# A change to a kernel

A Trainium2 kernel in raw Bass. Each change is traced through the code before it is run; then its result is given, and at the end why.

## The inputs

The reference program's inputs, by name, type and shape:

~~~text
x: float32 [32, 56, 128]
ctx_1024: float32 [32, 1500, 128]
L0_xattn_gamma: float32 [128]
L0_xattn_beta: float32 [128]
L1_xattn_Wqkv: float32 [128, 384]
L1_xattn_bqkv: float32 [384]
L1_xattn_Wos: float32 [128, 128]
L1_xattn_bos: float32 [128]
L1_xattn_Wq: float32 [128, 128]
L1_xattn_bq: float32 [128]
L1_xattn_Wkv: float32 [128, 256]
L1_xattn_bkv: float32 [256]
L1_xattn_Woc: float32 [128, 128]
L1_xattn_boc: float32 [128]
L1_xattn_W1: float32 [128, 512]
L1_xattn_b1: float32 [512]
L1_xattn_W2: float32 [512, 128]
L1_xattn_b2: float32 [128]
L2_xattn_Wq: float32 [128, 128]
L2_xattn_bq: float32 [128]
L2_xattn_Wk: float32 [128, 128]
L2_xattn_bk: float32 [128]
L2_xattn_Wv: float32 [128, 128]
L2_xattn_bv: float32 [128]
L2_xattn_W1: float32 [128, 128]
L2_xattn_b1: float32 [128]
L2_xattn_W2: float32 [128, 128]
L2_xattn_b2: float32 [128]
L2_xattn_W3: float32 [128, 128]
L2_xattn_b3: float32 [128]
L2_xattn_gamma: float32 [1]
L3_xattn_ln1_g: float32 [128]
L3_xattn_ln1_b: float32 [128]
L3_xattn_ln2_g: float32 [128]
L3_xattn_ln2_b: float32 [128]
L3_xattn_ln3_g: float32 [128]
L3_xattn_ln3_b: float32 [128]
L3_xattn_a1_wq: float32 [128, 128]
L3_xattn_a1_wk: float32 [128, 128]
L3_xattn_a1_wv: float32 [128, 128]
L3_xattn_a1_wo: float32 [128, 128]
L3_xattn_a1_bo: float32 [128]
L3_xattn_a2_wq: float32 [128, 128]
L3_xattn_a2_wk: float32 [128, 128]
L3_xattn_a2_wv: float32 [128, 128]
L3_xattn_a2_wo: float32 [128, 128]
L3_xattn_a2_bo: float32 [128]
L3_xattn_ff_w1: float32 [128, 1024]
L3_xattn_ff_b1: float32 [1024]
L3_xattn_ff_w2: float32 [512, 128]
L3_xattn_ff_b2: float32 [128]
L3_xattn_d_q1: float32 [1]
L3_xattn_d_k1: float32 [1]
L3_xattn_d_v1: float32 [1]
L3_xattn_d_w1: float32 [1]
L3_xattn_d_q2: float32 [1]
L3_xattn_d_k2: float32 [1]
L3_xattn_d_v2: float32 [1]
L3_xattn_d_w2: float32 [1]
~~~

## The kernel

This version passes the check below. Parts that the changes do not touch are left out, as marked.

~~~python
from contextlib import ExitStack
import concourse.bass as bass
from concourse import mybir
ALU = mybir.AluOpType
ACT = mybir.ActivationFunctionType
AX = mybir.AxisListType
F32 = mybir.dt.float32
F16 = mybir.dt.float16
BF16 = mybir.dt.bfloat16
B, NQ, NK, D = 32, 56, 1500, 128
H, DH = 16, 8
TOK = B * NQ
CH = 448
NCH = TOK // CH
KP, NJ = 125, 12
HQ = H * NQ
NT = HQ // 128
BANK = 512
# ... lines 19 to 35 left out
def sweep(engine, step, lag, buffers=2, aside=None, total=B):
# ... lines 37 to 47 left out
def memory(nc, ctx, tag):
    def sb(name, shape, dt=F32):
        return ctx.enter_context(nc.sbuf_tensor(tag + name, shape, dt))
    def ps(name, shape, dt=F32):
        return ctx.enter_context(nc.psum_tensor(tag + name, shape, dt))
# ... lines 53 to 63 left out
        sb, ps, sem = memory(nc, ctx, tag)
# ... lines 65 to 71 left out
class FirstPair:
    def __init__(self, nc, ctx, tag, ctx_in, ctx_turned):
        sb, ps, sem = memory(nc, ctx, tag)
        self.ctx_in, self.ctx_turned = ctx_in, ctx_turned
        self.ct = [sb(f"ct{p}", [128, 2, NK]) for p in range(2)]
        self.cn = [sb(f"cn{p}", [KP, 2, NJ, D]) for p in range(2)]
# ... lines 78 to 84 left out
    def load_rows(self, sp):
        for b in range(2):
            rows = self.ctx_in[b:b + 1].rearrange("o (p j) d -> (o p) j d", j=NJ)
            for lo, hi in CN_PARTS:
                sp.dma_start(self.cn[0][lo:hi, b, :, :], rows[lo:hi]).then_inc(self.cn_loaded[0], 16)
def weight_loads(m, w):
# ... lines 91 to 129 left out
    for k, name in enumerate(("L2_xattn_b1", "L2_xattn_b2", "L2_xattn_b3")):
# ... lines 131 to 134 left out
    for k, name in enumerate(("d_q1", "d_k1", "d_v1", "d_w1", "d_q2", "d_k2", "d_v2", "d_w2")):
# ... lines 136 to 139 left out
def load_phase(nc, m, w):
    with ExitStack() as ctx:
        sb, ps, sem = memory(nc, ctx, "load_")
# ... lines 143 to 147 left out
        first, turned, copied, clipped, exped, small = (
            sem(s) for s in ("first", "turned", "copied", "clipped", "exped", "small"))
        with nc.Block() as block:
            @block.sync
            def _(sp):
                sp.dma_start(m.ident[:, :], w["ident"]).then_inc(first, 16)
                sp.dma_start(xn[:, :, :], w["x"].rearrange("b q d -> (b q) d").rearrange("(t p) d -> p t d", p=128)
                             ).then_inc(first, 16)
                for k, name in enumerate(("Wq", "Wv", "W1", "W2", "W3")):
                    sp.dma_start(raw[:, k, :], w["L2_xattn_" + name]).then_inc(first, 16)
# ... lines 158 to 167 left out
            def _(pe):
                pe.wait_ge(first, 16 * 7)
# ... lines 170 to 201 left out
def linear_attention(nc, m, w, ctx_in, ctx_turned):
    with ExitStack() as ctx:
        sb, ps, sem = memory(nc, ctx, "l0_")
        cn = [sb(f"cn{r}", [KP, NJ, D]) for r in range(4)]
        neg = [sb(f"neg{p}", [KP, NJ, D]) for p in range(2)]
        phi = [sb(f"phi{p}", [KP, NJ, D]) for p in range(2)]
        half, quarter = sb("half", [KP, NJ // 2, D]), sb("quarter", [KP, NJ // 4, D])
# ... lines 209 to 226 left out
        with nc.Block() as block:
            @block.sync
            def _(sp):
                def step(n, r, live):
# ... lines 231 to 234 left out
                    rows = ctx_in[bass.ds(n, 1)].rearrange("o (p j) d -> (o p) j d", j=NJ)
# ... lines 236 to 255 left out
            def _(pe):
                pe.wait_ge(ones_set, 1)
                def step(n, r, live):
                    p = r % 2
                    if live(0):
                        pe.wait_ge(ctx_loaded[r], transfers(n, r, len(CN_PARTS), 4))
                        for j in range(NJ):
# ... lines 263 to 268 left out
                    if live(2):
# ... lines 270 to 272 left out
                        for j in range(NJ):
                            pe.matmul(kvp[:, p, 0:D], phi[p][:, j, :], cn[(r - 2) % 4][:, j, :],
                                      start=j == 0, stop=j == NJ - 1)
# ... lines 276 to 350 left out
    def __init__(self, sb, sem, tag, x, out, eps, gain=None, bias=None):
# ... lines 352 to 360 left out
def norm_pe(pe, m, nm, bank, x_ready):
# ... lines 362 to 364 left out
    for c in range(NCH):
        pe.wait_ge(nm.squared, c + 1)
        pe.matmul(bank[32 * c:32 * c + 32, 4, 0:CH], m.mean[:, 0:32], nm.square[:, cols(c)], start=True, stop=True,
                  tile_position=(0, 32 * c)).then_inc(nm.var_ready, 1)
    pe.wait_ge(nm.inverted, 1)
    for c in range(NCH):
        pe.matmul(bank[:, 4 + c, 0:CH], m.pick[32 * c:32 * c + 32, :], nm.rstd[32 * c:32 * c + 32, :],
                  start=True, stop=True, tile_position=(32 * c, 0)).then_inc(nm.spread, 1)
# ... lines 373 to 402 left out
        sb, ps, sem = memory(nc, ctx, "t0_")
        bank = ps("bank", [128, 8, BANK])
# ... lines 405 to 447 left out
def self_attention(nc, m):
    with ExitStack() as ctx:
        sb, ps, sem = memory(nc, ctx, "s1_")
# ... lines 451 to 467 left out
        names = ("set_once", "q_copied", "h_doubled", "k_spread", "s_done", "top_ready", "s_shifted", "exped",
                 "summed", "inverted", "p_ready", "p_turned", "p_copied", "v_done", "v_ready", "o_done", "o_out")
        (set_once, q_copied, h_doubled, k_spread, s_done, top_ready, s_shifted, exped,
# ... lines 471 to 482 left out
        with nc.Block() as block:
# ... lines 484 to 498 left out
            def _(pe):
                def step(n, p, live):
                    if live(0):
# ... lines 502 to 505 left out
                        for a in range(2):
                            for b in range(2):
                                last = pe.matmul(sp_[64 * b:64 * b + 64, 2 * p + a, 0:HALF * NQ],
                                                 ql[p][:, 64 * b:64 * b + 64],
                                                 kb[p][:, b, HALF * NQ * a:HALF * NQ * (a + 1)],
                                                 start=True, stop=True, tile_position=(0, 64 * b))
# ... lines 512 to 528 left out
                    if live(2):
# ... lines 530 to 533 left out
                        for b in range(2):
                            for a in range(2):
                                for g in range(4):
                                    last = pe.matmul(op[32 * g:32 * g + 32, NQ * b:NQ * b + NQ],
                                                     vs[p][:, b, a, 32 * g:32 * g + 32],
                                                     pt[p][:, 2 * g + a, 64 * b:64 * b + NQ],
                                                     start=a == 0, stop=a == 1, tile_position=(0, 32 * g),
# ... lines 541 to 572 left out
            def _(dve):
                def shift(n, p, live):
# ... lines 575 to 577 left out
                    dve.tensor_reduce(top[:, :].rearrange("p (a h) -> p a h", a=2), banks(p), AX.X, ALU.max,
                                      negate=True).then_inc(top_ready, 1)
                    dve.wait_ge(top_ready, n + 1)
# ... lines 581 to 594 left out
                def weights(n, p, live):
                    dve.wait_ge(exped, n + 1)
                    dve.reduce_sum(total[:, :], heads(e[p][:, :]), axis=AX.X).then_inc(summed, 1)
# ... lines 598 to 617 left out
def quantised_self_attention(nc, m):
    with ExitStack() as ctx:
        sb, ps, sem = memory(nc, ctx, "s3_")
# ... lines 621 to 651 left out
        with nc.Block() as block:
# ... lines 653 to 669 left out
            def _(pe):
                def step(n, p, live):
                    if live(0):
# ... lines 673 to 676 left out
                        for a in range(2):
                            for b in range(2):
                                last = pe.matmul(sp_[64 * b:64 * b + 64, 2 * p + a, 0:HALF * NQ],
                                                 ql[p][:, 64 * b:64 * b + 64],
                                                 kb[p][:, b, HALF * NQ * a:HALF * NQ * (a + 1)],
                                                 start=True, stop=True, tile_position=(0, 64 * b))
# ... lines 683 to 698 left out
                    if live(2):
# ... lines 700 to 703 left out
                        for b in range(2):
                            for a in range(2):
                                for g in range(4):
                                    last = pe.matmul(op[32 * g:32 * g + 32, NQ * b:NQ * b + NQ],
                                                     vs[p][:, b, a, 32 * g:32 * g + 32],
                                                     pt[p][:, 2 * g + a, 64 * b:64 * b + NQ],
                                                     start=a == 0, stop=a == 1, tile_position=(0, 32 * g),
# ... lines 711 to 745 left out
            def _(dve):
                def step(n, p, live):
                    if live(0):
                        dve.wait_ge(exped, n + 1)
                        dve.reduce_sum(total[:, :], heads(e[p][:, :]), axis=AX.X).then_inc(summed, 1)
# ... lines 751 to 789 left out
def tokens_l1_cross(nc, m, first_c1):
    with ExitStack() as ctx:
        sb, ps, sem = memory(nc, ctx, "t1_")
        bank = ps("bank", [128, 8, BANK])
# ... lines 794 to 797 left out
        with nc.Block() as block:
# ... lines 799 to 802 left out
            def _(dve):
                dve.reduce_sum(m.l2bs[:, :], m.l2b[:, :], axis=AX.X).then_inc(small, 1)
# ... lines 805 to 824 left out
            def _(act):
                act.wait_ge(small, 7)
                norm_act(act, m, n2, bank)
                for c in range(NCH):
                    act.wait_ge(qh_done, c + 1)
                    act.activation(m.qh[:, cols(c)], bank[:, c, 0:CH], ACT.Identity, bias=m.bq[:, 0:1]
# ... lines 831 to 836 left out
                                       bias=m.bqm[:, g:g + 1], scale=m.mask_rows[:, 2:3]).then_inc(qs_high, 1)
            @block.tensor
            def _(pe):
                for c in range(NCH):
                    pe.matmul(bank[:, 4 + c, 0:CH], m.wos[:, :], m.att[:, cols(c)], start=True, stop=True
                              ).then_inc(o_done, 1)
                norm_pe(pe, m, n2, bank, x_ready)
                for c in range(NCH):
                    pe.wait_ge(n2.normed, c + 1)
                    pe.matmul(bank[:, c, 0:CH], m.wq[:, :], m.h[:, cols(c)], start=True, stop=True
                              ).then_inc(qh_done, 1)
                for g in range(4):
                    for c in range(NCH):
                        i = g * NCH + c
                        if i >= 4:
                            pe.wait_ge(qs_low, i - 3)
                        pe.matmul(bank[:, 4 + i % 4, 0:CH], m.wqs[:, g, :], m.h[:, cols(c)], start=True, stop=True
                                  ).then_inc(qs_done, 1)
def cross_attention(nc, m, ctx_turned, first_c1):
    with ExitStack() as ctx:
        sb, ps, sem = memory(nc, ctx, "c1_")
        pair = lambda name, shape, d=F32: [sb(f"{name}{p}", shape, d) for p in range(2)]
        W = NK + 4
        GROUP = 3
        ct, ctx_loaded = first_c1.ct, first_c1.ct_loaded
        kh, kl = pair("kh", [128, W], F16), pair("kl", [128, W], F16)
        ks = pair("ks", [128, 4, W], F16)
        vx = pair("vx", [KP, NJ, 8, 32])
        qh = pair("qb", [128, HQ], F16)
        qs = pair("qs", [128, HQ // 2], F16)
        e = sb("e", [KP, 2 * GROUP, HQ])
        kf = sb("kf", [128, 3, 500])
        topt = sb("topt", [NT, 128], F16)
        part = sb("part", [128, NT, 3])
        top = sb("top", [128, NT])
        masked = sb("masked", [128, 3, NQ])
        stp = ps("stp", [128, 4, BANK])
        mxp = ps("mxp", [128, 2, BANK])
        pvp = ps("pvp", [128, BANK])
        pp = ps("pp", [128, BANK])
        stacked = [sem(f"stacked{p}") for p in range(2)]
        names = ("set_once", "k_done", "k_evicted", "k_high", "k_low", "v_done", "v_laid", "qh_spread",
                 "qs_spread", "piece_done", "piece_max", "top_ready", "top_turned", "top_copied", "shift_laid", "scored", "exped",
                 "weighed", "o_masked", "o_out")
        (set_once, k_done, k_evicted, k_high, k_low, v_done, v_laid, qh_spread,
         qs_spread, piece_done, piece_max, top_ready, top_turned, top_copied, shift_laid, scored, exped,
         weighed, o_masked, o_out) = (sem(s) for s in names)
        PAIRED = [((t, k), (t + 4, k)) for t in range(3) for k in range(3)] + [((3, 0), (3, 1)), ((3, 2),)]
        PIECES = len(PAIRED)
        K_SLOTS, V_SLOTS = (2, 3, 5), (6, 8, 9)
        SCORE_AT = 2
        WEIGH_AT = {7: (2, 0), 10: (2, 1), 1: (3, 2), 4: (3, 3)}
        GATHER_AT = 5
        SETS = 6
        ones_set = sem("ones_set")
        beat = sem("beat")
        with nc.Block() as block:
            @block.sync
            def _(sp):
                sp.wait_ge(set_once, SETS)
                def load(n, p):
                    sp.dma_start(ct[p][:, :], ctx_turned[bass.ds(n, 1)].rearrange("o d k -> (o d) k")
                                 ).then_inc(ctx_loaded[p], 16)
                def step(n, p, live):
                    if live(0) and live(2):
                        sp.wait_ge(v_done, 3 * n - 3)
                        load(n, p)
                    if live(1):
# ... lines 905 to 907 left out
                        if live(3):
                            wait_apart(sp, scored, NJ * (n - 2), beat)
                        sp.wait_ge(k_high, 3 * n)
                        for at in (0, 16):
                            for half in (0, 64):
                                for g in range(4):
                                    sp.dma_start(ks[r][half + at:half + at + 16, g, 0:NK],
                                                 kh[r][half + 16 * g:half + 16 * g + 16, 0:NK]
                                                 ).then_inc(stacked[r], 16)
                        sp.wait_ge(k_low, 3 * n)
                        for half in (0, 64):
                            for g in range(4):
                                sp.dma_start(ks[r][half + 48:half + 64, g, 0:NK],
                                             kl[r][half + 16 * g:half + 16 * g + 16, 0:NK]
                                             ).then_inc(stacked[r], 16)
                sweep(sp, step, 1)
            @block.gpsimd
            def _(pool):
                for p in range(2):
                    pool.memset(kh[p][:, NK:W], 0.0).then_inc(set_once, 1)
                    pool.memset(vx[p][:, :, 0:4, 3 * DH:32], 1.0).then_inc(set_once, 1)
                    pool.memset(vx[p][:, :, 4:8, DH:32], 1.0).then_inc(set_once, 1)
                def spread_queries(a, p, live):
                    if live(2):
                        pool.wait_ge(shift_laid, 2 * a)
                    if live(3):
                        pool.wait_ge(scored, NJ * (a - 1))
                    pool.tensor_tensor(qs[p][:, :].rearrange("p (g h q) -> p g h q", g=4, h=2),
                                       m.qst[:, :, tokens(a)].rearrange("p g (o q) -> p g o q", o=1)
                                       .to_broadcast([128, 4, 2, NQ]),
                                       m.mask_rows[:, 0:2].rearrange("p (o h u) -> p o h u", o=1, u=1)
                                       .to_broadcast([128, 4, 2, NQ]), ALU.mult).then_inc(qs_spread, 1)
                def split_keys(n, p, k, live):
                    c = slice(500 * k, 500 * k + 500)
                    if k == 0 and live(2):
                        pool.wait_ge(stacked[p], transfers(n - 2, p, 24))
                        pool.wait_ge(piece_max, PIECES * (n - 1))
                    wait_apart(pool, k_evicted, 3 * n + k + 1, beat)
                    pool.tensor_scalar(kh[p][:, c], kf[:, k, :], 1.0, 0.0, ALU.mult, ALU.add).then_inc(k_high, 1)
                    pool.wait_ge(k_high, 3 * n + k + 1)
                    pool.tensor_tensor(kl[p][:, c], kf[:, k, :], kh[p][:, c], ALU.subtract).then_inc(k_low, 1)
                def lay_shift(a, p, more):
                    def product(row, at, t, tiles, c, width):
                        return pool.tensor_tensor(
                            qs[p][row:row + NT, at:at + tiles * width].rearrange("p (t c) -> p t c", t=tiles),
                            topt[:, c:c + width].rearrange("p (o c) -> p o c", o=1).to_broadcast([NT, tiles, width]),
                            m.ident[0:NT, t:t + tiles].rearrange("p (t o) -> p t o", o=1)
                            .to_broadcast([NT, tiles, width]), ALU.mult)
                    pool.wait_ge(qs_spread, a + 1)
                    if more:
                        pool.wait_ge(k_low, 3 * a + 6)
                    pool.wait_ge(top_copied, a + 1)
                    product(32, 0, 0, 3, 0, 128)
                    product(32, 384, 3, 1, 0, 64).then_inc(shift_laid, 1)
                    pool.wait_ge(shift_laid, 2 * a + 1)
                    product(96, 0, 3, 1, 64, 64)
                    product(96, 64, 4, 3, 0, 128).then_inc(shift_laid, 1)
                def step(n, p, live):
                    if live(1):
                        spread_queries(n - 1, 1 - p, live)
                    if live(0):
                        if live(2):
                            pool.wait_ge(shift_laid, 2 * n - 2)
                            pool.wait_ge(piece_max, PIECES * (n - 1))
                        pool.tensor_tensor(qh[p][:, :].rearrange("p (h q) -> p h q", h=H),
                                           m.qh[:, tokens(n)].rearrange("p (o q) -> p o q", o=1)
                                           .to_broadcast([128, H, NQ]),
                                           m.mask_head[:, :].rearrange("p (h o) -> p h o", o=1)
                                           .to_broadcast([128, H, NQ]), ALU.mult).then_inc(qh_spread, 1)
                        for k in range(3):
                            split_keys(n, p, k, live)
                    if live(1):
                        lay_shift(n - 1, 1 - p, live(0))
                sweep(pool, step, 1)
            @block.tensor
            def _(pe):
                def project_k(n, p, k, live):
                    if k == 0:
                        pe.wait_ge(ctx_loaded[p], transfers(n, p))
                        if live(2):
                            pe.wait_ge(v_laid, 3 * n - 3)
                            pe.wait_ge(top_copied, n - 1)
                        elif live(1):
                            pe.wait_ge(k_evicted, 3 * n)
                    else:
                        pe.wait_ge(k_evicted, 3 * n + k)
                    pe.matmul(pp[:, 0:500], m.wkv[:, 0:D], ct[p][:, 500 * k:500 * k + 500], start=True, stop=True
                              ).then_inc(k_done, 1)
                def project_v(a, p, k, more):
                    if k:
                        pe.wait_ge(v_laid, 3 * a + k)
                    elif more:
                        pe.wait_ge(k_evicted, 3 * a + 6)
                    else:
                        pe.wait_ge(k_evicted, 3 * a + 3)
                    for c in range(4):
                        j = 4 * k + c
                        last = pe.matmul(pp[0:KP, 128 * c:128 * c + 128], ct[p][:, KP * j:KP * j + KP],
                                         m.wkv[:, D:2 * D], start=True, stop=True)
                    last.then_inc(v_done, 1)
                def pieces(a, p, s, first):
                    if s == 0:
                        pe.wait_ge(k_high, 3 * a + 3)
                        pe.wait_ge(qh_spread, a + 1)
                    if s or not first:
                        pe.wait_ge(piece_max, PIECES * a + s)
                    for i, (t, k) in enumerate(PAIRED[s]):
                        c = 500 * k
                        if t == 3:
                            last = pe.matmul(mxp[:, i, 0:500], qh[p][:, 128 * t:128 * t + 128], kh[p][:, c:c + 500],
                                             start=True, stop=True)
                        else:
                            r = 64 * i
                            last = pe.matmul(mxp[:, i, 0:500], qh[p][r:r + 64, 128 * t:128 * t + 128],
                                             kh[p][r:r + 64, c:c + 500], start=True, stop=True, tile_position=(r, 0))
                    last.then_inc(piece_done, 1)
                def score(a, p, j, first):
                    if j == 0:
                        if first:
                            pe.wait_ge(set_once, SETS)
                            pe.wait_ge(ones_set, 2)
                        pe.wait_ge(stacked[p], transfers(a, p, 24))
                        pe.wait_ge(qs_spread, a + 1)
                        pe.wait_ge(shift_laid, 2 * a + 2)
                    if j >= 2 or not first:
                        pe.wait_ge(exped, NJ * a + j - 1)
                    for g in range(4):
                        for half in range(2):
                            r = 64 * half
                            last = pe.matmul(stp[:, 2 * (j % 2) + half, 112 * g:112 * g + 112],
                                             ks[p][r:r + 64, g, KP * j:KP * j + 128],
                                             qs[p][r:r + 64, 112 * g:112 * g + 112], start=True, stop=True,
                                             tile_position=(r, 0))
                    last.then_inc(scored, 1)
                def weigh(a, p, k, first):
                    pe.wait_ge(exped, NJ * a + GROUP * (k + 1))
                    if k == 0:
                        pe.wait_ge(v_laid, 3 * a + 3)
                        if not first:
                            pe.wait_ge(o_masked, 2 * a)
                    for j in range(GROUP * k, GROUP * (k + 1)):
                        for g in range(8):
                            q = 32 * (g % 4)
                            h, width, c = (3 * g, 3 * NQ, 0) if g < 4 else (8 + g, NQ, 3 * NQ)
                            last = pe.matmul(pvp[q:q + 32, c:c + width], vx[p][:, j, g, :],
                                             e[:, j % (2 * GROUP), NQ * h:NQ * h + width], start=(j == 0 and g < 4),
                                             stop=j == NJ - 1, tile_position=(0, q), skip_group_check=True)
                        last.then_inc(weighed, 1)
                def step(n, p, live):
                    for s in range(NJ):
# ... lines 1058 to 1065 left out
                        if live(1) and s < PIECES:
# ... lines 1067 to 1069 left out
                        if s < SCORE_AT and live(3):
                            score(n - 3, 1 - p, NJ + s - SCORE_AT, False)
                        if live(1) and s == NJ - 1:
                            pe.wait_ge(top_ready, n)
                            pe.wait_ge(v_laid, 3 * n)
                            pe.transpose(pp[0:NT, 0:128], top[:, :], m.ident[:, :]).then_inc(top_turned, 1)
                sweep(pe, step, 3)
            @block.scalar
            def _(act):
                def exponentials(a, j, later):
                    act.wait_ge(scored, NJ * a + j + 1)
                    if j >= 2 * GROUP or later:
                        act.wait_ge(weighed, NJ * a + j + 1 - 2 * GROUP)
# ... lines 1083 to 1085 left out
                def step(n, p, live):
                    for j in range(NJ):
# ... lines 1088 to 1094 left out
                        if live(1) and j in V_SLOTS:
                            a, r, k = n - 1, 1 - p, V_SLOTS.index(j)
                            if k == 0 and not live(2):
                                act.wait_ge(set_once, SETS)
                            act.wait_ge(v_done, 3 * a + k + 1)
                            if k == 0 and live(3):
                                act.wait_ge(weighed, NJ * (n - 2))
                            v = pp[0:KP, 0:512].rearrange("p (j c) -> p j c", j=4)
                            act.activation(vx[r][:, 4 * k:4 * k + 4, 0:4, 0:24],
                                           v[:, :, 0:96].rearrange("p j (g c) -> p j g c", g=4), ACT.Copy)
                            act.activation(vx[r][:, 4 * k:4 * k + 4, 4:8, 0:DH],
                                           v[:, :, 96:128].rearrange("p j (g c) -> p j g c", g=4), ACT.Copy
                                           ).then_inc(v_laid, 1)
                        if j >= SCORE_AT and live(2):
                            exponentials(n - 2, j - SCORE_AT, live(3))
                        if j < SCORE_AT and live(3):
                            exponentials(n - 3, NJ + j - SCORE_AT, True)
                sweep(act, step, 3)
            @block.vector
            def _(dve):
                for p in range(2):
                    dve.memset(ks[p][:, :, :], 1.0).then_inc(ones_set, 1)
                def gather(a, live3):
                    dve.wait_ge(weighed, NJ * (a + 1))
                    if live3:
                        dve.wait_ge(o_out, a)
                    dve.tensor_tensor(masked[:, :, :], pvp[:, 0:3 * NQ].rearrange("p (h q) -> p h q", h=3),
                                      m.mask_triple[:, :].rearrange("p (h o) -> p h o", o=1)
                                      .to_broadcast([128, 3, NQ]), ALU.mult).then_inc(o_masked, 1)
                    dve.tensor_copy(m.rb[:, tokens(a)], pvp[:, 3 * NQ:4 * NQ]).then_inc(o_masked, 1)
                    dve.wait_ge(o_masked, 2 * a + 1)
                    dve.reduce_sum(m.ra[:, tokens(a)], masked[:, :, :].rearrange("p h q -> p q h"), axis=AX.X
                                   ).then_inc(o_out, 1)
                def piece_maxima(a, s, first):
                    dve.wait_ge(piece_done, PIECES * a + s + 1)
                    if s == 0 and not first:
                        dve.wait_ge(top_ready, a)
                    t, k = PAIRED[s][0]
                    if t < 3:
                        dve.reduce_max(part[:, t:t + 5:4, k:k + 1], mxp[:, 0:2, 0:500], axis=AX.X).then_inc(piece_max, 1)
                    else:
                        width = len(PAIRED[s])
                        dve.reduce_max(part[:, t, k:k + width], mxp[:, 0:width, 0:500], axis=AX.X
                                       ).then_inc(piece_max, 1)
                def step(n, p, live):
                    for j in range(NJ):
                        if j == GATHER_AT and live(3):
                            gather(n - 3, live(4))
                        if live(1) and j == NJ - 1:
                            dve.wait_ge(top_turned, n)
                            if live(2):
                                dve.wait_ge(shift_laid, 2 * n - 2)
                            dve.tensor_copy(topt[:, :], pp[0:NT, 0:128]).then_inc(top_copied, 1)
                        if live(1) and j < PIECES:
                            piece_maxima(n - 1, j, not live(2))
                        if live(1) and j == PIECES - 1:
                            dve.wait_ge(piece_max, PIECES * n)
                            if live(2):
                                dve.wait_ge(top_turned, n - 1)
                            dve.tensor_reduce(top[:, :], part[:, :, :], AX.X, ALU.max, negate=True
                                              ).then_inc(top_ready, 1)
                sweep(dve, step, 3)
def tokens_l1_l2(nc, m, first_f2):
    with ExitStack() as ctx:
        sb, ps, sem = memory(nc, ctx, "t2_")
        bank = ps("bank", [128, 8, BANK])
        inv = sb("inv", [128, CH])
        boc = sb("boc", [128, 1])
        hid = sb("hid", [128, 4, CH])
        n3 = Norm(sb, sem, "n3", m.x, m.h, m.eps6)
        bias_done, bias_out, sums_done, inverted, spread, scaled, o_done, x_ready = (
            sem(s) for s in ("bias_done", "bias_out", "sums_done", "inverted", "spread", "scaled", "o_done", "x_ready"))
        up_done, hid_ready, down_done, y_ready, q_done, q_out, qk_done, qk_out = (
            sem(s) for s in ("up_done", "hid_ready", "down_done", "y_ready", "q_done", "q_out", "qk_done", "qk_out"))
        NU = NCH * NF
        with nc.Block() as block:
            @block.sync
            def _(sp):
                first_f2.load_turned(sp)
                first_f2.load_rows(sp)
            @block.vector
            def _(dve):
                dve.wait_ge(bias_done, 1)
                dve.tensor_tensor(boc[:, :], bank[:, 7, 0:1], m.boc[:, :], ALU.add).then_inc(bias_out, 1)
                dve.wait_ge(sums_done, 1)
                dve.reciprocal(inv[:, :], bank[:, 0, 0:CH]).then_inc(inverted, 1)
                for c in range(NCH):
                    for k, part in enumerate((m.ra, m.rb)):
                        dve.wait_ge(spread, 2 * c + k + 1)
                        dve.tensor_tensor(part[:, cols(c)], part[:, cols(c)], bank[:, 4 * k + c, 0:CH], ALU.mult
                                          ).then_inc(scaled, 1)
# ... lines 1186 to 1213 left out
            def _(pe):
                pe.matmul(bank[:, 7, 0:1], m.woca[:, :], m.bva[:, :], start=True, stop=False)
                pe.matmul(bank[:, 7, 0:1], m.wocb[:, :], m.bvb[:, :], start=False, stop=True).then_inc(bias_done, 1)
                for k, part in enumerate((m.ra, m.rb)):
                    for c in range(NCH):
                        last = pe.matmul(bank[32 * c:32 * c + 32, 0, 0:CH], m.den_rows[:, 32 * k:32 * k + 32],
                                         part[:, cols(c)], start=k == 0, stop=k == 1, tile_position=(0, 32 * c))
                last.then_inc(sums_done, 1)
                pe.wait_ge(inverted, 1)
                for c in range(NCH):
                    for k in range(2):
                        pe.matmul(bank[:, 4 * k + c, 0:CH], m.den_cols[32 * c:32 * c + 32, 128 * k:128 * k + 128],
                                  inv[32 * c:32 * c + 32, :], start=True, stop=True, tile_position=(32 * c, 0)
# ... lines 1227 to 1265 left out
def full_attention(nc, m, ctx_in, ctx_turned, first_f2):
    with ExitStack() as ctx:
        sb, ps, sem = memory(nc, ctx, "f2_")
        pair = lambda name, shape, d=F32: [sb(f"{name}{p}", shape, d) for p in range(2)]
        ROWS = 128
# ... lines 1271 to 1275 left out
        part = sb("part", [ROWS, 4])
# ... lines 1277 to 1282 left out
        pt = pair("pt", [KP, NJ, ROWS])
# ... lines 1284 to 1289 left out
        names = ("set_once", "q_copied", "bk_done", "s_done", "max_ready", "top_ready", "shift_ready",
                 "exped", "summed", "inverted", "p_turned", "p_copied", "o_done", "o_copied", "o_turned", "o_out")
        (set_once, q_copied, bk_done, s_done, max_ready, top_ready, shift_ready,
# ... lines 1293 to 1298 left out
        with nc.Block() as block:
            @block.sync
            def _(sp):
                def step(n, p, live):
# ... lines 1303 to 1308 left out
                    if live(2):
                        if live(3):
                            sp.wait_ge(o_done, n - 2)
                        for b in range(2):
                            rows = ctx_in[bass.ds(2 * (n - 1) + b, 1)].rearrange("o (p j) d -> (o p) j d", j=NJ)
# ... lines 1314 to 1321 left out
            def _(pe):
# ... lines 1323 to 1332 left out
                def step(n, p, live):
                    if live(0):
# ... lines 1335 to 1340 left out
                        for k in range(3):
                            if live(1):
                                pe.wait_ge(exped, 3 * n - 2 + k)
                            for b, c in enumerate(HALVES):
                                last = pe.matmul(sp_[c:c + 64, k, 0:500], ql[p][:, 1, c:c + 64],
                                                 ct[p][:, b, 500 * k:500 * k + 500], start=True, stop=True,
                                                 tile_position=(0, c))
                            last.then_inc(s_done, 1)
                    if live(2):
# ... lines 1350 to 1353 left out
                        for j in range(NJ):
                            for b, c in enumerate(HALVES):
                                last = pe.matmul(op[c:c + 64, 0:D], pt[p][:, j, c:c + 64], cn[p][:, b, j, :],
                                                 start=j == 0, stop=j == NJ - 1, tile_position=(0, c))
# ... lines 1358 to 1394 left out
            def _(dve):
                def step(n, p, live):
                    if live(0):
                        for k in range(3):
# ... lines 1399 to 1401 left out
                            dve.reduce_max(part[:, k:k + 1], sp_[:, k, 0:500], axis=AX.X).then_inc(max_ready, 1)
                        dve.wait_ge(max_ready, 4 * n + 3)
                        if live(1):
                            dve.wait_ge(top_ready, n)
                        dve.reduce_max(part[:, 3:4], part[:, 0:3], axis=AX.X).then_inc(max_ready, 1)
# ... lines 1407 to 1410 left out
                        dve.tensor_tensor(top[:, :], bkp[:, 0:1], part[:, 3:4], ALU.add).then_inc(top_ready, 1)
                        dve.wait_ge(top_ready, n + 1)
# ... lines 1413 to 1422 left out
                    if live(0):
# ... lines 1424 to 1426 left out
                        dve.reduce_sum(total[:, :], sums[p][:, :], axis=AX.X).then_inc(summed, 1)
# ... lines 1428 to 1436 left out
def quantise(dve, out, rounded, clipped_buf, clipped, value, done):
    dve.tensor_scalar(clipped_buf, rounded, ROUND, 127.0, ALU.subtract, ALU.min).then_inc(clipped, 1)
    dve.wait_ge(clipped, value)
    dve.tensor_scalar(out, clipped_buf, -128.0, None, ALU.max).then_inc(done, 1)
def tokens_l2_l3(nc, m):
    with ExitStack() as ctx:
        sb, ps, sem = memory(nc, ctx, "t3_")
        bank = ps("bank", [128, 8, BANK])
# ... lines 1445 to 1512 left out
        sb, ps, sem = memory(nc, ctx, "t4_")
        bank = ps("bank", [128, 8, BANK])
# ... lines 1515 to 1527 left out
                              ).then_inc(o_done, 1)
                norm_pe(pe, m, n5, bank, x_ready)
                for c in range(NCH):
                    pe.wait_ge(n5.normed, c + 1)
                    pe.matmul(bank[:, c, 0:CH], m.a2wq[:, :], m.h[:, cols(c)], start=True, stop=True
                              ).then_inc(q_done, 1)
            @block.scalar
            def _(act):
                norm_act(act, m, n5, bank)
                for c in range(NCH):
                    act.wait_ge(q_done, c + 1)
                    act.activation(qr[:, cols(c)], bank[:, c, 0:CH], ACT.Identity, bias=m.round[:, 0:1],
                                   scale=m.rdelta[:, 4:5]).then_inc(q_rounded, 1)
            @block.vector
            def _(dve):
                for c in range(NCH):
                    dve.tensor_scalar(m.att[:, cols(c)], m.att[:, cols(c)], m.oscale[:, 0:1], None, ALU.mult
                                      ).then_inc(scaled, 1)
                for c in range(NCH):
                    dve.wait_ge(o_done, c + 1)
                    dve.scalar_tensor_tensor(out=m.x[:, cols(c)], in0=bank[:, 4 + c, 0:CH], scalar=m.a1bo[:, 0:1],
                                             in1=m.x[:, cols(c)], op0=ALU.add, op1=ALU.add).then_inc(x_ready, 1)
                dve.wait_ge(x_ready, NCH)
                norm_dve(dve, m, n5, bank)
                for c in range(NCH):
                    dve.wait_ge(q_rounded, c + 1)
                    quantise(dve, m.qi[:, cols(c)], qr[:, cols(c)], qc[:, cols(c)], q_clipped, c + 1, q_out)
def quantised_cross_attention(nc, m, ctx_turned, first_c3):
    with ExitStack() as ctx:
        sb, ps, sem = memory(nc, ctx, "c3_")
        pair = lambda name, shape, d=F32: [sb(f"{name}{p}", shape, d) for p in range(2)]
        W = NK + 4
        HALF = NK // 2
        PROJECT = (0, 1, 2, 4, 5, 6)
        WEIGH = {4: (0, 6), 6: (6, NJ)}
        TURN_LAG = 3
        E_BUFFERS = 4
        USED_BACK = [4 if t >= E_BUFFERS else NT if t == 3 else 3 for t in range(NT)]
        ct, ctx_loaded = first_c3.ct, first_c3.ct_loaded
        ki = pair("ki", [128, NK], BF16)
        vi = pair("vi", [KP, NJ, D], BF16)
        rounded = pair("rounded", [128, 512])
        clamped = pair("clamped", [128, 512])
        qb = pair("qb", [128, HQ], BF16)
        e = [sb(f"e{t}", [128, NK]) for t in range(E_BUFFERS)]
        ph = [sb(f"ph{t}", [128, W], F16) for t in range(E_BUFFERS)]
        half = sb("half", [128, NT, 2])
        total, inv = sb("total", [128, NT]), sb("inv", [128, NT])
        pt = pair("pt", [KP, NJ, HQ], BF16)
        masked = sb("masked", [128, 4, NQ])
        sp_ = ps("sp", [128, 4, BANK])
        tp = ps("tp", [128, 2, 2 * BANK], F16)
        op = ps("op", [128, BANK])
        pp = ps("pp", [128, BANK])
        names = ("set_once", "proj_done", "proj_rounded", "proj_clamped", "proj_ready", "q_spread",
                 "s_done", "exped", "totalled", "inverted", "p_ready", "p_turned", "p_copied", "weighed", "o_masked",
                 "o_out")
        (set_once, proj_done, proj_rounded, proj_clamped, proj_ready, q_spread,
         s_done, exped, totalled, inverted, p_ready, p_turned, p_copied, weighed, o_masked,
         o_out) = (sem(s) for s in names)
        beat = sem("beat")
        with nc.Block() as block:
            @block.sync
            def _(sp):
                def step(n, p, live):
                    if live(2):
                        sp.wait_ge(proj_done, 6 * (n - 1))
                        sp.dma_start(ct[p][:, :], ctx_turned[bass.ds(n, 1)].rearrange("o d k -> (o d) k")
                                     ).then_inc(ctx_loaded[p], 16)
                sweep(sp, step, 0)
            @block.gpsimd
            def _(pool):
                for t in range(E_BUFFERS):
                    pool.memset(ph[t][:, NK:W], 0.0).then_inc(set_once, 1)
                def clip(n, p, k, live):
                    i = 6 * n + k
                    rows, width = (128, 500) if k < 3 else (KP, 512)
# ... lines 1605 to 1607 left out
                    pool.tensor_scalar(clamped[k % 2][0:rows, 0:width], rounded[k % 2][0:rows, 0:width],
                                       ROUND + 127.0, ROUND - 128.0, ALU.min, ALU.max).then_inc(proj_clamped, 1)
                    if k < 3 and live(2):
                        pool.wait_ge(s_done, 2 * NT * (n - 1))
                    if k >= 3 and live(2):
                        pool.wait_ge(weighed, NJ * (n - 2) + 4 * (k - 2))
# ... lines 1614 to 1616 left out
                    pool.tensor_scalar(out, clamped[k % 2][0:rows, 0:width], -ROUND, 1.0, ALU.add, ALU.mult
                                       ).then_inc(proj_ready, 1)
                def step(n, p, live):
                    if live(0):
                        if live(2):
                            pool.wait_ge(s_done, 2 * NT * (n - 1))
# ... lines 1623 to 1627 left out
                    for t in range(NT):
                        if live(1):
                            i = NT * (n - 1) + t
# ... lines 1631 to 1637 left out
            def _(pe):
# ... lines 1639 to 1653 left out
                def score(a, p, t, h, first):
# ... lines 1655 to 1657 left out
                    if t or not first:
                        pe.wait_ge(exped, 2 * NT * a + 2 * t + h - 1)
# ... lines 1660 to 1664 left out
                def turn(a, p, t, h, first):
                    if h == 0:
                        pe.wait_ge(p_ready, NT * a + t + 1)
                    if not (first and t == 0):
                        pe.wait_ge(p_copied, 2 * (NT * a + t) + h - 1)
# ... lines 1670 to 1674 left out
                def weigh(a, p, j, first):
                    if j == 0:
                        pe.wait_ge(p_copied, 2 * NT * (a + 1))
                        pe.wait_ge(proj_ready, 6 * a + 6)
                        if not first:
                            pe.wait_ge(o_masked, a)
                    for g in range(4):
                        last = pe.matmul(op[32 * g:32 * g + 32, 0:224], vi[p][:, j, 32 * g:32 * g + 32],
                                         pt[p][:, j, 224 * g:224 * g + 224], start=j == 0, stop=j == NJ - 1,
                                         tile_position=(0, 32 * g))
                    last.then_inc(weighed, 1)
                def step(n, p, live):
                    for t in range(NT):
                        for h in range(2):
                            if live(1):
                                score(n - 1, 1 - p, t, h, not live(2))
                            if t < TURN_LAG and live(2):
                                turn(n - 2, p, NT - TURN_LAG + t, h, False)
# ... lines 1693 to 1696 left out
                        if t in WEIGH and live(2):
                            for j in range(*WEIGH[t]):
# ... lines 1699 to 1701 left out
            def _(act):
                def step(n, p, live):
                    for t in range(NT):
                        if live(1):
                            i = NT * (n - 1) + t
# ... lines 1707 to 1714 left out
                        if live(0) and t in PROJECT:
# ... lines 1716 to 1720 left out
                            rows, width, d = (128, 500, 5) if k < 3 else (KP, 512, 6)
                            act.activation(rounded[k % 2][0:rows, 0:width], pp[0:rows, 0:width], ACT.Identity,
# ... lines 1723 to 1726 left out
            def _(dve):
                dve.wait_ge(set_once, E_BUFFERS)
                def copy_turned(a, p, t, h):
                    dve.wait_ge(p_turned, 2 * (NT * a + t) + h + 1)
# ... lines 1731 to 1733 left out
                def invert(a, t):
                    i = NT * a + t
                    dve.wait_ge(totalled, i + 1)
                    dve.reciprocal(inv[:, t:t + 1], total[:, t:t + 1]).then_inc(inverted, 1)
                def weights(a, t, first):
                    i = NT * a + t
                    dve.wait_ge(inverted, i + 1)
                    if t >= E_BUFFERS or not first:
# ... lines 1742 to 1744 left out
                def step(n, p, live):
                    for t in range(NT):
                        if t == 0:
                            made = live(2)
                            item = (n - 2, NT - 1)
                            first = not live(3)
                        else:
                            made = live(1)
                            item = (n - 1, t - 1)
                            first = not live(2)
                        for h in range(2):
                            if t < TURN_LAG and live(2):
                                copy_turned(n - 2, p, NT - TURN_LAG + t, h)
                            if t >= TURN_LAG and live(1):
                                if t == TURN_LAG and h == 0 and live(3):
                                    dve.wait_ge(weighed, NJ * (n - 2))
# ... lines 1761 to 1763 left out
                        if made:
                            weights(*item, first)
                    if live(2):
                        dve.wait_ge(weighed, NJ * (n - 1))
# ... lines 1768 to 1773 left out
                        dve.reduce_sum(m.att[:, tokens(n - 2)], masked[:, :, :].rearrange("p h q -> p q h"),
                                       axis=AX.X).then_inc(o_out, 1)
# ... lines 1776 to 1778 left out
        sb, ps, sem = memory(nc, ctx, "t5_")
        bank = ps("bank", [128, 8, BANK])
# ... lines 1781 to 1882 left out
def build(nc, w, out_dram):
    with ExitStack() as ctx:
        ctx.enter_context(nc.allow_non_contiguous_dma(reason="biases as columns, weights by head group"))
        m = Mem()
        def sb(name, shape, dt=F32):
            return ctx.enter_context(nc.sbuf_tensor(name, shape, dt))
# ... lines 1889 to 1930 left out
        with ExitStack() as mid:
            m.ra = mid.enter_context(nc.sbuf_tensor("ra", [128, TOK], F32))
            m.rb = mid.enter_context(nc.sbuf_tensor("rb", [128, TOK], F32))
            with ExitStack() as c2:
                m.qh = c2.enter_context(nc.sbuf_tensor("qh_", [128, TOK], F16))
# ... lines 1936 to 1998 left out
~~~

## The check

Each version is built for the chip and then run in the instruction-level simulator with its race detector on. The run must end, and the outputs must be finite and agree with the reference within bounds. A version can fail by a data race, a semaphore race, a deadlock, NaN or inf, wrong values, a read of memory that it has not written, or a refusal by the build. The simulator fills memory that was never written with NaN and refuses most reads of bytes that still belong to an earlier tile. The race detector takes semaphore waits and drains, with what follows from them, as order. Queue order serves between TensorE's matmuls and transposes, except in the row-tile case below; on another engine it does not order a compute instruction's write after an earlier compute instruction's read, whatever the distance. It also counts as data races, when nothing orders them, two engines on one PSUM bank and 32-partition quadrant, reads included; two matmuls from different row tiles of one tiling mode into one bank and quadrant; and two Pool instructions in which different Q7 cores both read or both write the same 16 partitions, the cores being counted from each operand's start partition. A wait on an engine's compute instruction covers its earlier compute instructions. Most reads of SBUF or PSUM bytes last written under another tensor's name are refused, padding included.

## Change 1, to the kernel above

~~~diff
--- before.py
+++ after.py
@@ -867,7 +867,7 @@
         e = sb("e", [KP, 2 * GROUP, HQ])
         kf = sb("kf", [128, 3, 500])
         topt = sb("topt", [NT, 128], F16)
-        part = sb("part", [128, NT, 3])
+        part = sb("part", [128, NT, 6])
         top = sb("top", [128, NT])
         masked = sb("masked", [128, 3, NQ])
         stp = ps("stp", [128, 4, BANK])
@@ -941,7 +941,7 @@
                     c = slice(500 * k, 500 * k + 500)
                     if k == 0 and live(2):
                         pool.wait_ge(stacked[p], transfers(n - 2, p, 24))
-                        pool.wait_ge(piece_max, PIECES * (n - 1))
+                        pool.wait_ge(piece_max, 2 * PIECES * (n - 1))
                     wait_apart(pool, k_evicted, 3 * n + k + 1, beat)
                     pool.tensor_scalar(kh[p][:, c], kf[:, k, :], 1.0, 0.0, ALU.mult, ALU.add).then_inc(k_high, 1)
                     pool.wait_ge(k_high, 3 * n + k + 1)
@@ -968,7 +968,7 @@
                     if live(0):
                         if live(2):
                             pool.wait_ge(shift_laid, 2 * n - 2)
-                            pool.wait_ge(piece_max, PIECES * (n - 1))
+                            pool.wait_ge(piece_max, 2 * PIECES * (n - 1))
                         pool.tensor_tensor(qh[p][:, :].rearrange("p (h q) -> p h q", h=H),
                                            m.qh[:, tokens(n)].rearrange("p (o q) -> p o q", o=1)
                                            .to_broadcast([128, H, NQ]),
@@ -1009,18 +1009,20 @@
                     if s == 0:
                         pe.wait_ge(k_high, 3 * a + 3)
                         pe.wait_ge(qh_spread, a + 1)
-                    if s or not first:
-                        pe.wait_ge(piece_max, PIECES * a + s)
-                    for i, (t, k) in enumerate(PAIRED[s]):
-                        c = 500 * k
-                        if t == 3:
-                            last = pe.matmul(mxp[:, i, 0:500], qh[p][:, 128 * t:128 * t + 128], kh[p][:, c:c + 500],
-                                             start=True, stop=True)
-                        else:
-                            r = 64 * i
-                            last = pe.matmul(mxp[:, i, 0:500], qh[p][r:r + 64, 128 * t:128 * t + 128],
-                                             kh[p][r:r + 64, c:c + 500], start=True, stop=True, tile_position=(r, 0))
-                    last.then_inc(piece_done, 1)
+                    for side in range(2):
+                        done = 2 * (PIECES * a + s) + side
+                        if s or not first:
+                            pe.wait_ge(piece_max, done - 1)
+                        for i, (t, k) in enumerate(PAIRED[s]):
+                            c, out = 500 * k + 250 * side, mxp[:, i, 250 * side:250 * side + 250]
+                            if t == 3:
+                                last = pe.matmul(out, qh[p][:, 128 * t:128 * t + 128], kh[p][:, c:c + 250],
+                                                 start=True, stop=True)
+                            else:
+                                r = 64 * i
+                                last = pe.matmul(out, qh[p][r:r + 64, 128 * t:128 * t + 128], kh[p][r:r + 64, c:c + 250],
+                                                 start=True, stop=True, tile_position=(r, 0))
+                        last.then_inc(piece_done, 1)
                 def score(a, p, j, first):
                     if j == 0:
                         if first:
@@ -1126,16 +1128,17 @@
                     dve.reduce_sum(m.ra[:, tokens(a)], masked[:, :, :].rearrange("p h q -> p q h"), axis=AX.X
                                    ).then_inc(o_out, 1)
                 def piece_maxima(a, s, first):
-                    dve.wait_ge(piece_done, PIECES * a + s + 1)
-                    if s == 0 and not first:
-                        dve.wait_ge(top_ready, a)
                     t, k = PAIRED[s][0]
-                    if t < 3:
-                        dve.reduce_max(part[:, t:t + 5:4, k:k + 1], mxp[:, 0:2, 0:500], axis=AX.X).then_inc(piece_max, 1)
-                    else:
-                        width = len(PAIRED[s])
-                        dve.reduce_max(part[:, t, k:k + width], mxp[:, 0:width, 0:500], axis=AX.X
-                                       ).then_inc(piece_max, 1)
+                    for side in range(2):
+                        dve.wait_ge(piece_done, 2 * (PIECES * a + s) + side + 1)
+                        if s == 0 and side == 0 and not first:
+                            dve.wait_ge(top_ready, a)
+                        width, c = len(PAIRED[s]), 2 * k + side
+                        source = mxp[:, 0:width, 250 * side:250 * side + 250]
+                        if t < 3:
+                            dve.reduce_max(part[:, t:t + 5:4, c:c + 1], source, axis=AX.X).then_inc(piece_max, 1)
+                        else:
+                            dve.reduce_max(part[:, t, c:c + 2 * width - 1:2], source, axis=AX.X).then_inc(piece_max, 1)
                 def step(n, p, live):
                     for j in range(NJ):
                         if j == GATHER_AT and live(3):
@@ -1148,7 +1151,7 @@
                         if live(1) and j < PIECES:
                             piece_maxima(n - 1, j, not live(2))
                         if live(1) and j == PIECES - 1:
-                            dve.wait_ge(piece_max, PIECES * n)
+                            dve.wait_ge(piece_max, 2 * PIECES * n)
                             if live(2):
                                 dve.wait_ge(top_turned, n - 1)
                             dve.tensor_reduce(top[:, :], part[:, :, :], AX.X, ALU.max, negate=True
~~~

### Trace

1. The hunks in order:
- `part` grows from `[128, NT, 3]` to `[128, NT, 6]`, F32 in SBUF.
- `split_keys`, at `k == 0`: the `piece_max` target becomes `2 * PIECES * (n - 1)`.
- Pool `step`, before `qh[p]` is rewritten: the same target change.
- `pieces` on TensorE: each piece becomes two sides of 250 columns. Both go to `mxp[:, i, ...]`, at columns 0:250 and 250:500. The wait is now `piece_max >= done - 1`, and `piece_done` rises once per side.
- `piece_maxima` on VectorE: two reductions per piece, a `piece_done` target per side, `piece_max` raised per side, columns `c = 2 * k + side` of `part`.
- DVE `step`: the wait before `tensor_reduce` becomes `2 * PIECES * n`.

2. Size and shape of `part`. A row goes from 7·3·4 = 84 bytes to 7·6·4 = 168 bytes, a growth of 84. The full space total cannot be formed from the printed lines, and the growth is small. `PIECES` is 3·3 + 2 = 11.

3. Does every cell of `part` get written before `tensor_reduce(top[:, :], part[:, :, :], ...)`?
- For t = 0, `part[:, 0:5:4, c:c+1]` covers rows 0 and 4. For t = 2, `2:7:4` covers rows 2 and 6. With k in 0..2 and side in 0..1, c takes 0..5. Rows 0, 1, 2, 4, 5 and 6 are complete.
- For t = 3, s = 9: k = 0 and width = 2, so the slice is `c:c+3:2`, giving columns 0, 2 on side 0 and 1, 3 on side 1.
- For s = 10: k = 2 and width = 1, so the slice is `c:c+1:2`, giving columns 4 and 5. Row 3 is complete.
- The source `mxp[:, 0:width, 250*side:...]` has 2 or 1 banks by 250. Reduced over X it gives 2 or 1 values, matching each output's element count. There is one PSUM input and an SBUF output, which is legal for VectorE. Coverage closes.

4. Are the new matmul operands legal and correct? The output is 250 fp32 = 1000 bytes, starting at byte 0 or 1000 of a bank and ending at byte 2000, inside 2048. The keys read are `kh[p][..., c:c + 250]` with c = 500k + 250·side, so the last run is 1250:1500, within NK. Both were written by `split_keys`, covered by `k_high >= 3 * a + 3`. The maximum over two halves equals the maximum over 500 columns. Each matmul is a whole group with `start=True, stop=True`. The second side's start clears the written bits of the bank, but nothing accumulates there, so the values of side 0 stay.

5. Counts of the totals. Image a gives 22 increments of `piece_max`. Pool's target `2 * PIECES * (n - 1)` at n = 2 is 22, all of image 0, which last used `qh[0]` and `kh[0]`. DVE's `2 * PIECES * n` at n = 1 is 22, the end of image 0. Both agree.

6. Could the new waits form a cycle? For a = 0, s = 1, side 0, `done` = 2 and PE waits for `piece_max >= 1`. That increment needs `piece_done >= 1`, already issued. For a = 1, s = 0, side 0, `done` = 22 and the wait is for 21. The last side, a = 1, s = 10, side 1, has `done` = 43 and waits for 42. Each target lies below what earlier sides of the same stream can produce. The new PE wait is weaker than an all-done wait, so no cycle arises from it.

7. What does the weaker wait protect? Side number `done` may be written once `done - 1` reductions are finished, so reduction number `done - 1` (counting from zero) may still be running. That one reads the other half of the columns. Reuse of the same bytes is covered: side `done` overwrites the bytes of side `done - 2`, whose reduction is the (`done - 1`)-th increment. The byte overlap closes.

8. Do the two halves share a bank? `mxp` is `ps("mxp", [128, 2, BANK])` with `BANK = 512`, so index i is one 2 KiB bank, and columns 0:250 and 250:500 both lie in it. The stationary operand has 128 columns, so each output covers all four quadrants, and the reductions read all 128 partitions. The Trainium skill's page on PSUM says that a TensorE write and a VectorE read in one bank and quadrant at once collide even at disjoint columns, and that the guard must be by bank and quadrant.

9. First trip, a = 0, s = 0, `first` true.
- PE, side 0: no `piece_max` wait. It writes banks 0 and 1 at columns 0:250 and raises `piece_done` to 1.
- PE, side 1: `if s or not first` is false, so there is no wait either. It writes banks 0 and 1 at columns 250:500 and raises `piece_done` to 2.
- DVE, side 0: `dve.wait_ge(piece_done, 2 * (PIECES * a + s) + side + 1)` is satisfied at 1. `reduce_max` reads `mxp[:, 0:2, 0:250]`.

Is anything between the PE side 1 matmuls and the DVE side 0 read ordered? DVE's read waits for only 1, which side 0 alone gives. PE's side 1 waits for nothing that DVE does. No edge runs in either direction, so PE writes bank 0 while DVE may read bank 0.

10. Middle trip, a = 0, s = 5.
- Side 0: `done` = 10, PE waits for `piece_max >= 9`. The tenth reduction, s = 4 side 1, reads columns 250:500 and was released by `piece_done >= 10`, already raised. PE writes columns 0:250 of the same banks with no order against it.
- Side 1: `done` = 11, wait for 10. The eleventh reduction, s = 5 side 0, is released by `piece_done >= 11`, and PE writes columns 250:500 beside it.

The pattern repeats on every side. Lines left out of PE's `step` (1058 to 1069) could only run before or after the whole `pieces` call, so they cannot separate side 0 from side 1 within it.

11. Row tiles. For t < 3, i = 0 uses rows 0 to 63 into bank 0 and i = 1 uses rows 64 to 127 into bank 1, on both sides, so the two row tiles of one mode never share a bank. At s = 9 the full-array matmuls follow row-tiled ones in bank 1: the wait at `done` = 18 is for 17, which does not cover s = 8 side 1. That is a different tiling mode, so the "one tiling mode" condition is not met; the finding does not depend on it.

12. Weighing. Values, counts, coverage and legality close, and no hang arises. The one fault is the missing order between a PE write and a DVE read in a shared bank and quadrant of `mxp`. It is met first at a = 0, s = 0, with no semaphore path in either direction, and recurs at nearly every later side. The check counts two engines on one bank and quadrant as a data race, reads included. The forecast is a PSUM bank conflict, reported as a data race.

Verdict before the run: it fails with a data race (chance of passing: 3 in 100).

### Result

The version failed with a data race.

~~~text
PsumBankConflict: PSUM bank conflict (core 0): DVE READ(c1_mxp) and the earlier PE WRITE(c1_mxp) both use PSUM bank 4, partitions 0-31, and nothing orders them: the earlier instruction is PE instruction #1437 and engine DVE is only synchronized with PE instructions through #1436.
Prior Instruction I-2718 :  PE Matmult out=[dt.float32@c1_mxp_set+250:[[1024, 128], [1, 250]]] in=[dt.float16@c1_kh0_set+250:[[1504, 64], [1, 250]], dt.float16@c1_qb0_set:[[896, 64], [1, 128]]] start_tensor_calc=True stop_tensor_calc=True tile_size=(64, 128) tile_position=(0, 0) 
Current Instruction I-5239 : DVE TensorReduce wait:S[c1_piece_done]>=1 out=[dt.float32@c1_part_set:[[42, 128], [24, 2]]] in=[dt.float32@c1_mxp_set:[[1024, 128], [512, 2], [1, 250]]] op=AluOpType.max axis=AxisListType.X  update:S[c1_piece_max]++1
~~~

## Trying a fix

Step 9 found this: I-5239 reads `mxp` columns 0:250 after `piece_done` 1, covering PE through #1436, while I-2718, PE #1437, writes side 1 at `mxp+250` in the same bank 4. Each side must wait for every earlier reduction: `done`, including the first `side` 1.

~~~diff
--- before.py
+++ after.py
@@ -1012,6 +1012,6 @@
                     for side in range(2):
                         done = 2 * (PIECES * a + s) + side
-                        if s or not first:
-                            pe.wait_ge(piece_max, done - 1)
+                        if s or side or not first:
+                            pe.wait_ge(piece_max, done)
                         for i, (t, k) in enumerate(PAIRED[s]):
                             c, out = 500 * k + 250 * side, mxp[:, i, 250 * side:250 * side + 250]
~~~

Exactly `done` reductions precede each side, so PE and VectorE alternate on both banks, and the change of tiling at s = 9 is ordered too. The new risk is a cycle: side 1 now needs VectorE to reach the same s. `gather` at 5 needs weighing that `WEIGH_AT` places at 4, and the other waits concern earlier work, so none is expected. Left-out lines and a hidden later fault remain the risk. Chance of passing: 92 in 100.

The patched version passed the check.

The patched version passed, so this order satisfies the check and ends without a deadlock; it was not run on a chip. The patch cures the fault and keeps both 250-column sides, `part` and the doubled counts. It gives up the matmuls of one side running beside the reduction of the side before, which the shared banks do not allow. The forecast's placing of the weighing at 4 rests on `WEIGH_AT` and on left-out lines of PE's `step`, so that part was a guess.

## Why change 1 failed

The rule is bank and quadrant rather than bytes; it comes from the check and from the PSUM page that step 8 cites. Before the change each bank was written at most once per piece, and `piece_max` >= `PIECES * a + s` counted every earlier reduction.

A chip would be harmed when the two accesses overlap. The page says that the hardware does not arbitrate, raises `PSUM_COLLISION` and mostly returns wrong data to colliding reads, disjoint columns included.

The trace in hindsight. The forecast before the first run was right. Step 9 decided it, and the message names exactly its pair.

Step 10 has one false sentence: "The pattern repeats on every side." Side 0 of `s = 0` has no earlier reduction at `a = 0`. At later images `pe.wait_ge(top_ready, n)` already covers it, because DVE raises `top_ready` after waiting for `2 * PIECES * n`. All 11 side 1 writes per image stay exposed in the failing version. For side 0 at `s` of 1 or more, left-out lines of PE's `step` could add order, so that part is likely only.

The failing run settles the bank question of step 8. The patched version, which keeps the halves, the columns of `part` and the doubled counts, passed, so the values and the absence of a hang that steps 3 to 6 argue for are borne out in the simulator, with the stronger wait.

To carry over. When a matmul and its reduction are split into column halves of one PSUM bank, check that each TensorE write is also ordered against the other half's VectorE read wherever they share a quadrant: either the write waits for the read, or the read waits for the write. A wait that protects only the reused bytes leaves the bank and quadrant unguarded.
